# Final-tile tail of the DLRM tower: the PSUM evacuations of the top MLP are shared between ScalarE and VectorE

A Trainium2 kernel in raw Bass, reviewed for correctness before it was run.

## The reference

~~~python
import numpy as np
import jax
import jax.numpy as jnp
def _softmax(x, axis=-1):
    return jax.nn.softmax(x, axis=axis)
def _gelu(x):
    return jax.nn.gelu(x, approximate=True)
def _silu(x):
    return jax.nn.silu(x)
def _sigmoid(x):
    return jax.nn.sigmoid(x)
def _layernorm(x, axis=-1, eps=1e-05):
    m = jnp.mean(x, axis=axis, keepdims=True)
    v = jnp.var(x, axis=axis, keepdims=True)
    return (x - m) / jnp.sqrt(v + eps)
def _scatter_add(tgt, idx, src, axis=0):
    return tgt.at[idx].add(src)
def _segment_sum(src, seg, n):
    return jax.ops.segment_sum(src, seg, n)
kernel_name = 'mk_dlrm_tower_d1_rec_r8_cec4bd'
def setup_inputs(seed: int=0):
    np.random.seed(seed)
    _w = jnp.asarray
    def _rec_inputs():
        import jax
        import jax.numpy as jnp
        _tk = jax.random.key(seed)
        dense_ctx = jax.random.normal(jax.random.fold_in(_tk, 190), (2048, 16), jnp.float32)
        ids = jnp.stack([jax.random.randint(jax.random.fold_in(_tk, 200 + f), (2048,), 0, v, jnp.int32) for f, v in enumerate([1000, 12500, 1000, 1000, 1250, 12500, 125000, 1000, 1250, 12500, 1000, 1000, 1250, 1000, 12500, 12500, 1000, 1000, 12500, 1000, 1000, 1000, 1000, 1000, 1000, 12500, 12500, 12500, 1000, 1000, 1000, 1000])], axis=1)
        tbl_0 = 0.05 * jax.random.normal(jax.random.fold_in(_tk, 500 + 0), (1000, 128), jnp.float32)
        tbl_1 = 0.05 * jax.random.normal(jax.random.fold_in(_tk, 500 + 1), (12500, 128), jnp.float32)
        tbl_2 = 0.05 * jax.random.normal(jax.random.fold_in(_tk, 500 + 2), (1000, 128), jnp.float32)
        tbl_3 = 0.05 * jax.random.normal(jax.random.fold_in(_tk, 500 + 3), (1000, 128), jnp.float32)
        tbl_4 = 0.05 * jax.random.normal(jax.random.fold_in(_tk, 500 + 4), (1250, 128), jnp.float32)
        tbl_5 = 0.05 * jax.random.normal(jax.random.fold_in(_tk, 500 + 5), (12500, 128), jnp.float32)
        tbl_6 = 0.05 * jax.random.normal(jax.random.fold_in(_tk, 500 + 6), (125000, 128), jnp.float32)
        tbl_7 = 0.05 * jax.random.normal(jax.random.fold_in(_tk, 500 + 7), (1000, 128), jnp.float32)
        tbl_8 = 0.05 * jax.random.normal(jax.random.fold_in(_tk, 500 + 8), (1250, 128), jnp.float32)
        tbl_9 = 0.05 * jax.random.normal(jax.random.fold_in(_tk, 500 + 9), (12500, 128), jnp.float32)
        tbl_10 = 0.05 * jax.random.normal(jax.random.fold_in(_tk, 500 + 10), (1000, 128), jnp.float32)
        tbl_11 = 0.05 * jax.random.normal(jax.random.fold_in(_tk, 500 + 11), (1000, 128), jnp.float32)
        tbl_12 = 0.05 * jax.random.normal(jax.random.fold_in(_tk, 500 + 12), (1250, 128), jnp.float32)
        tbl_13 = 0.05 * jax.random.normal(jax.random.fold_in(_tk, 500 + 13), (1000, 128), jnp.float32)
        tbl_14 = 0.05 * jax.random.normal(jax.random.fold_in(_tk, 500 + 14), (12500, 128), jnp.float32)
        tbl_15 = 0.05 * jax.random.normal(jax.random.fold_in(_tk, 500 + 15), (12500, 128), jnp.float32)
        tbl_16 = 0.05 * jax.random.normal(jax.random.fold_in(_tk, 500 + 16), (1000, 128), jnp.float32)
        tbl_17 = 0.05 * jax.random.normal(jax.random.fold_in(_tk, 500 + 17), (1000, 128), jnp.float32)
        tbl_18 = 0.05 * jax.random.normal(jax.random.fold_in(_tk, 500 + 18), (12500, 128), jnp.float32)
        tbl_19 = 0.05 * jax.random.normal(jax.random.fold_in(_tk, 500 + 19), (1000, 128), jnp.float32)
        tbl_20 = 0.05 * jax.random.normal(jax.random.fold_in(_tk, 500 + 20), (1000, 128), jnp.float32)
        tbl_21 = 0.05 * jax.random.normal(jax.random.fold_in(_tk, 500 + 21), (1000, 128), jnp.float32)
        tbl_22 = 0.05 * jax.random.normal(jax.random.fold_in(_tk, 500 + 22), (1000, 128), jnp.float32)
        tbl_23 = 0.05 * jax.random.normal(jax.random.fold_in(_tk, 500 + 23), (1000, 128), jnp.float32)
        tbl_24 = 0.05 * jax.random.normal(jax.random.fold_in(_tk, 500 + 24), (1000, 128), jnp.float32)
        tbl_25 = 0.05 * jax.random.normal(jax.random.fold_in(_tk, 500 + 25), (12500, 128), jnp.float32)
        tbl_26 = 0.05 * jax.random.normal(jax.random.fold_in(_tk, 500 + 26), (12500, 128), jnp.float32)
        tbl_27 = 0.05 * jax.random.normal(jax.random.fold_in(_tk, 500 + 27), (12500, 128), jnp.float32)
        tbl_28 = 0.05 * jax.random.normal(jax.random.fold_in(_tk, 500 + 28), (1000, 128), jnp.float32)
        tbl_29 = 0.05 * jax.random.normal(jax.random.fold_in(_tk, 500 + 29), (1000, 128), jnp.float32)
        tbl_30 = 0.05 * jax.random.normal(jax.random.fold_in(_tk, 500 + 30), (1000, 128), jnp.float32)
        tbl_31 = 0.05 * jax.random.normal(jax.random.fold_in(_tk, 500 + 31), (1000, 128), jnp.float32)
        _rk = jax.random.fold_in(_tk, 7)
        W_top1 = 0.0441942 * jax.random.normal(jax.random.fold_in(_tk, 801), (512, 512), jnp.float32)
        W_top2 = 0.0441942 * jax.random.normal(jax.random.fold_in(_tk, 802), (512, 256), jnp.float32)
        W_top3 = 0.0625 * jax.random.normal(jax.random.fold_in(_tk, 803), (256, 1), jnp.float32)
        b_top1 = jnp.zeros((512,), jnp.float32)
        b_top2 = jnp.zeros((256,), jnp.float32)
        return (dense_ctx, ids, tbl_0, tbl_1, tbl_2, tbl_3, tbl_4, tbl_5, tbl_6, tbl_7, tbl_8, tbl_9, tbl_10, tbl_11, tbl_12, tbl_13, tbl_14, tbl_15, tbl_16, tbl_17, tbl_18, tbl_19, tbl_20, tbl_21, tbl_22, tbl_23, tbl_24, tbl_25, tbl_26, tbl_27, tbl_28, tbl_29, tbl_30, tbl_31, W_top1, b_top1, W_top2, b_top2, W_top3)
    dense_ctx, ids, tbl_0, tbl_1, tbl_2, tbl_3, tbl_4, tbl_5, tbl_6, tbl_7, tbl_8, tbl_9, tbl_10, tbl_11, tbl_12, tbl_13, tbl_14, tbl_15, tbl_16, tbl_17, tbl_18, tbl_19, tbl_20, tbl_21, tbl_22, tbl_23, tbl_24, tbl_25, tbl_26, tbl_27, tbl_28, tbl_29, tbl_30, tbl_31, W_top1, b_top1, W_top2, b_top2, W_top3 = _rec_inputs()
    def _L0_rec_setup():
        import jax, jax.numpy as jnp
        import numpy as np
        B, F, D = (2048, 32, 128)
        key = jax.random.key(seed)
        inputs = jax.random.normal(key, (B, F, D), dtype=jnp.float32)
        return {'inputs': inputs}
    _L0_rec_all = _L0_rec_setup()
    _L0_rec_in = {k: v for k, v in _L0_rec_all.items() if k in ()}
    del _L0_rec_all
    return {'dense_ctx': dense_ctx, 'ids': ids, 'tbl_0': tbl_0, 'tbl_1': tbl_1, 'tbl_2': tbl_2, 'tbl_3': tbl_3, 'tbl_4': tbl_4, 'tbl_5': tbl_5, 'tbl_6': tbl_6, 'tbl_7': tbl_7, 'tbl_8': tbl_8, 'tbl_9': tbl_9, 'tbl_10': tbl_10, 'tbl_11': tbl_11, 'tbl_12': tbl_12, 'tbl_13': tbl_13, 'tbl_14': tbl_14, 'tbl_15': tbl_15, 'tbl_16': tbl_16, 'tbl_17': tbl_17, 'tbl_18': tbl_18, 'tbl_19': tbl_19, 'tbl_20': tbl_20, 'tbl_21': tbl_21, 'tbl_22': tbl_22, 'tbl_23': tbl_23, 'tbl_24': tbl_24, 'tbl_25': tbl_25, 'tbl_26': tbl_26, 'tbl_27': tbl_27, 'tbl_28': tbl_28, 'tbl_29': tbl_29, 'tbl_30': tbl_30, 'tbl_31': tbl_31, 'W_top1': W_top1, 'b_top1': b_top1, 'W_top2': W_top2, 'b_top2': b_top2, 'W_top3': W_top3}
def reference(dense_ctx, ids, tbl_0, tbl_1, tbl_2, tbl_3, tbl_4, tbl_5, tbl_6, tbl_7, tbl_8, tbl_9, tbl_10, tbl_11, tbl_12, tbl_13, tbl_14, tbl_15, tbl_16, tbl_17, tbl_18, tbl_19, tbl_20, tbl_21, tbl_22, tbl_23, tbl_24, tbl_25, tbl_26, tbl_27, tbl_28, tbl_29, tbl_30, tbl_31, W_top1, b_top1, W_top2, b_top2, W_top3):
    import jax
    import jax.numpy as jnp
    def _L0_rec_ref(inputs):
        import jax, jax.numpy as jnp
        import numpy as np
        B, F, D = (2048, 32, 128)
        dot_products = jnp.einsum('bfd,bgd->bfg', inputs, inputs)
        num_feas = inputs.shape[1]
        iu, ju = jnp.triu_indices(num_feas, k=1)
        return dot_products[:, iu, ju]
    e = jnp.stack([tbl_0[ids[:, 0]], tbl_1[ids[:, 1]], tbl_2[ids[:, 2]], tbl_3[ids[:, 3]], tbl_4[ids[:, 4]], tbl_5[ids[:, 5]], tbl_6[ids[:, 6]], tbl_7[ids[:, 7]], tbl_8[ids[:, 8]], tbl_9[ids[:, 9]], tbl_10[ids[:, 10]], tbl_11[ids[:, 11]], tbl_12[ids[:, 12]], tbl_13[ids[:, 13]], tbl_14[ids[:, 14]], tbl_15[ids[:, 15]], tbl_16[ids[:, 16]], tbl_17[ids[:, 17]], tbl_18[ids[:, 18]], tbl_19[ids[:, 19]], tbl_20[ids[:, 20]], tbl_21[ids[:, 21]], tbl_22[ids[:, 22]], tbl_23[ids[:, 23]], tbl_24[ids[:, 24]], tbl_25[ids[:, 25]], tbl_26[ids[:, 26]], tbl_27[ids[:, 27]], tbl_28[ids[:, 28]], tbl_29[ids[:, 29]], tbl_30[ids[:, 30]], tbl_31[ids[:, 31]]], axis=1)
    z = _L0_rec_ref(e)
    z = z.reshape(z.shape[0], -1)
    h = jnp.concatenate([z, dense_ctx], axis=1)
    h = jnp.maximum(h @ W_top1 + b_top1, 0.0)
    h = jnp.maximum(h @ W_top2 + b_top2, 0.0)
    y = h @ W_top3
    return y
_drawn_inputs = setup_inputs
def setup_inputs(seed=0):
    import zlib
    import numpy as np
    out = dict(_drawn_inputs(seed))
    spreads = {'b_top1': (0.0, 0.1), 'b_top2': (0.0, 0.1)}
    factors = {}
    for name, (base, spread) in spreads.items():
        noise = np.random.default_rng([zlib.crc32(name.encode()), seed]).standard_normal(out[name].shape)
        drawn = base * np.exp(spread * noise) if base else spread * noise
        out[name] = jnp.asarray(drawn.astype(out[name].dtype))
    for name, factor in factors.items():
        out[name] = (out[name] * factor).astype(out[name].dtype)
    return out
~~~

## The kernel before

This version passed the check below.

~~~python
from contextlib import ExitStack
import concourse.bass as bass
from concourse import mybir
F32 = mybir.dt.float32
F32R = mybir.dt.float32r
I32 = mybir.dt.int32
ALU = mybir.AluOpType
ACT = mybir.ActivationFunctionType
P = 128
N_FEAT = 32
N_DENSE = 16
HALF = N_FEAT // 2
N_SEL = 12
SEL_ROWS = 1000
SEL_K = 8
SEL_P = SEL_ROWS // SEL_K
SEL_P16 = SEL_P // 16 * 16
K_HALF = SEL_K // 2
N_GATH = N_FEAT - N_SEL
CHUNK = 4
CHUNKS = [(c, min(CHUNK, N_GATH - c)) for c in range(0, N_GATH, CHUNK)]
NC = len(CHUNKS)
PAIR = 2 * P
Q = P // 4
UNITS = N_SEL // 2
UNIT_SLOTS = 2
HALF_SLOTS = 3
RAW_SLOTS = 4
SPLIT_K = 2
def feature_slots(shapes):
    small = [f for f in range(N_FEAT) if shapes[f][0] == SEL_ROWS]
    selected = small[:N_SEL]
    return selected, [f for f in range(N_FEAT) if f not in selected]
def weight_rows(slots):
    def pair(a, b):
        i, j = sorted((slots[a], slots[b]))
        return i * N_FEAT - i * (i + 1) // 2 + j - i - 1
    n_pairs = N_FEAT * (N_FEAT - 1) // 2
    rows = []
    for g in range(HALF):
        for f in range(N_FEAT):
            h = f - HALF
            if f < HALF:
                rows.append(pair(f, g + HALF))
            elif h < g:
                rows.append(pair(f, g + HALF))
            elif h > g:
                rows.append(pair(g, h))
            else:
                rows.append(n_pairs + g)
    return rows
def dlrm_tower(nc, dense, ids, ids_selected, tables_selected, tables_gathered,
               w1, b1, w2, b2, w3, identity, row_numbers, upper_mask, out):
    n_samples = ids.shape[0]
    n_tiles = n_samples // P
    n_pairs = n_tiles // 2
    last = n_pairs - 1
    h1_n, h2_n = w2.shape
    K1, K2, K3 = w1.shape[0] // P, h1_n // P, h2_n // P
    assert n_pairs >= 3 and (K1, K2, K3) == (4, 4, 2) and NC == 5 and UNITS == 6 and n_pairs >= 4
    with ExitStack() as ctx:
        def sb(name, shape, dt=F32):
            return ctx.enter_context(nc.sbuf_tensor(name, shape, dt))
        def psum(name, shape, dt=F32):
            return ctx.enter_context(nc.psum_tensor(name, shape, dt))
        def sem(name):
            return ctx.enter_context(nc.semaphore(name))
        rows_T = sb("rows_T", [P, 2, P, N_FEAT])
        table_hi = sb("table_hi", [P, N_SEL, SEL_K, P], F32R)
        table_lo = sb("table_lo", [P, N_SEL, SEL_K, P], F32R)
        gathered = sb("gathered", [P, 2, N_GATH, P])
        onehot = sb("onehot", [P, HALF_SLOTS, K_HALF, 2, PAIR], F32R)
        id_rows = sb("id_rows", [P, UNIT_SLOTS, 2, PAIR], I32)
        tile_ids = sb("tile_ids", [P, n_tiles, N_GATH], I32)
        dense_sb = sb("dense_sb", [P, n_tiles, N_DENSE])
        ident = sb("ident", [P, P])
        row_no = sb("row_no", [P, SEL_K])
        mask = sb("mask", [P, HALF, HALF], I32)
        pairs = sb("pairs", [P, 2, N_FEAT, N_FEAT])
        w1_sb = sb("w1_sb", [P, K1, h1_n])
        w2_sb = sb("w2_sb", [P, K2, h2_n])
        vectors = sb("vectors", [P, K2 + 2 * K3])
        b1_sb, b2_sb, w3_sb = vectors[:, 0:K2], vectors[:, K2:K2 + K3], vectors[:, K2 + K3:]
        x0 = sb("x0", [P, K1, PAIR])
        x1 = sb("x1", [P, K2, PAIR])
        x2 = x0[:, 0:K3, :]
        y_sb = x1[:, 0, 0:2 * Q].rearrange("p (t s) -> p t s", t=2)
        raw_slots = [pairs[:, 0, :, :].rearrange("p g f -> p (g f)"),
                     pairs[:, 1, :, :].rearrange("p g f -> p (g f)"),
                     x0[:, :, :].rearrange("p k s -> p (k s)"),
                     x1[:, :, :].rearrange("p k s -> p (k s)")]
        def raw(f):
            return raw_slots[f % RAW_SLOTS]
        sel_ps = psum("sel_ps", [P, 2, 2, PAIR])
        gram_ps = psum("gram_ps", [P, 4 * 16 * N_FEAT])
        work_ps = psum("work_ps", [P, 2, CHUNK, P])
        chunk_bank = [0, 1, 1, 0, 0, 1, 0, 1, 0, 1]
        pairs_bank = [0, 1]
        def layer_ps(bank, n):
            return work_ps[:, bank, 2 * n:2 * n + 2, :].rearrange("p a s -> p (a s)")
        def doubles():
            return gram_ps[:, :].rearrange("p (s a g) -> p s a g", a=2, g=N_FEAT)
        def singles():
            return gram_ps[:, 0:P * N_FEAT // 4].rearrange("p (s g) -> p s g", g=N_FEAT)
        row_no_in = sem("row_no_in")
        ident_in = sem("ident_in")
        consts_in = sem("consts_in")
        weights_in = sem("weights_in")
        table_in = [sem(f"table_in{f}") for f in range(N_SEL)]
        id_row_in = [sem(f"id_row_in{s}") for s in range(UNIT_SLOTS)]
        first_ids_in = sem("first_ids_in")
        tile_ids_in = sem("tile_ids_in")
        chunk_in = [[sem(f"chunk_in{b}_{c}") for c in range(NC)] for b in range(2)]
        hi_ready = sem("hi_ready")
        table_ready = sem("table_ready")
        onehot_ready = sem("onehot_ready")
        onehot_used = sem("onehot_used")
        sel_moved = sem("sel_moved")
        chunk_turned = sem("chunk_turned")
        chunk_moved = sem("chunk_moved")
        gram_done = sem("gram_done")
        gram_read = sem("gram_read")
        pairs_merged = sem("pairs_merged")
        pairs_ready = sem("pairs_ready")
        x0_done = sem("x0_done")
        x0_ready = sem("x0_ready")
        x1_done = sem("x1_done")
        x1_ready = sem("x1_ready")
        x2_done = sem("x2_done")
        x2_ready = sem("x2_ready")
        y_done = sem("y_done")
        y_ready = sem("y_ready")
        out_stored = sem("out_stored")
        def at(i, o, per_pair, more=0):
            return i * per_pair + (o * per_pair + more)
        def out_rows(first):
            return out[:, bass.ds(first, PAIR)].rearrange("o (t q s) -> (o q) t s", t=2, q=4)
        def known_first(i, o):
            return isinstance(i, int) and i + o == 0
        block = ctx.enter_context(nc.Block())
        @block.sync
        def _(sp):
            def load_id_rows(i, o, u):
                slot = u % UNIT_SLOTS
                if u >= UNIT_SLOTS:
                    sp.wait_ge(onehot_ready, at(i, o, 2 * UNITS, 2 * (u - UNIT_SLOTS + 1)))
                elif not known_first(i, o):
                    sp.wait_ge(onehot_ready, at(i, o - 1, 2 * UNITS, 2 * (u + UNITS - UNIT_SLOTS + 1)))
                rows = ids_selected[2 * u:2 * u + 2, bass.ds(at(i, o, PAIR), PAIR)]
                sp.dma_start(id_rows[:, slot, :, :], rows.unsqueeze(0).broadcast_to([P, 2, PAIR])
                             ).then_inc(id_row_in[slot], 16)
            def load_table(f):
                if f >= RAW_SLOTS:
                    sp.wait_ge(table_ready, f - RAW_SLOTS + 1)
                sp.dma_start(raw(f)[0:SEL_P16, :], tables_selected[f, 0:SEL_P16, :]).then_inc(table_in[f], 16)
                sp.dma_start(raw(f)[SEL_P16:SEL_P, :], tables_selected[f, SEL_P16:SEL_P, :]
                             ).then_inc(table_in[f], 16)
            sp.dma_start(row_no[:, :], row_numbers).then_inc(row_no_in, 16)
            load_id_rows(0, 0, 0)
            load_table(0)
            load_table(1)
            load_id_rows(0, 0, 1)
            load_table(2)
            sp.dma_start(ident[:, :], identity).then_inc(ident_in, 16)
            load_table(3)
            for u in range(2, UNITS):
                load_table(2 * u)
                load_id_rows(0, 0, u)
                load_table(2 * u + 1)
            sp.dma_start(mask[:, :, :], upper_mask).then_inc(consts_in, 16)
            for q in range(4):
                sp.dma_start(dense_sb[32 * q:32 * q + 32, :, :],
                             dense.rearrange("(t s q) k -> q s t k", s=P // 4, q=4)[q]).then_inc(consts_in, 16)
            load_id_rows(0, 1, 0)
            load_id_rows(0, 1, 1)
            for src, dst in ((w1.rearrange("(k p) n -> p k n", p=P), w1_sb[:, :, :]),
                             (w2.rearrange("(k p) n -> p k n", p=P), w2_sb[:, :, :]),
                             (w3, w3_sb[:, :]), (b1, b1_sb[:, :]), (b2, b2_sb[:, :])):
                sp.dma_start(dst, src).then_inc(weights_in, 16)
            for u in range(2, UNITS):
                load_id_rows(0, 1, u)
            with sp.Fori(0, n_pairs - 2) as i:
                for u in range(UNITS):
                    load_id_rows(i, 2, u)
            sp.wait_ge(out_stored, n_pairs * 16)
        @block.gpsimd
        def _(pool):
            for p in range(n_pairs):
                for t in range(2):
                    if p == 0 and t == 0:
                        pool.wait_ge(first_ids_in, 16)
                    elif p == 0:
                        pool.wait_ge(tile_ids_in, 16)
                    for c, (first, n) in enumerate(CHUNKS):
                        if p > 0:
                            pool.wait_ge(chunk_turned, 2 * NC * (p - 1) + NC * t + c + 1)
                        pool.nop(nofuse=True)
                        for g in range(first, first + n):
                            slot_id = tile_ids[:, 2 * p + t, g:g + 1]
                            nc.gpsimd.indirect_dma_start(
                                gathered[:, t, g, :], None, tables_gathered[g],
                                bass.IndirectOffsetOnAxis(ap=slot_id, axis=0)).then_inc(chunk_in[t][c], 16)
        @block.tensor
        def _(pe):
            def turn(i, o, cc, bank=None):
                t, c = divmod(cc, NC)
                first, n = CHUNKS[c]
                pe.wait_ge(chunk_in[t][c], at(i, o, 16 * n, 16 * n))
                first_pair = known_first(i, o)
                if bank is not None:
                    pe.wait_ge(chunk_moved, at(i, o, 2 * NC, cc))
                elif cc == 1 and not first_pair:
                    pe.wait_ge(sel_moved, at(i, o, UNITS, 2))
                elif cc in (3, 5) and not first_pair:
                    pe.wait_ge(x0_ready, at(i, o - 1, 2, 1 if cc == 3 else 2))
                elif cc in (6, 7) and not first_pair:
                    pe.wait_ge(x1_ready, at(i, o - 1, 2, cc - 5))
                elif cc >= 2:
                    earlier = max(b for b in range(cc) if chunk_bank[b] == chunk_bank[cc])
                    pe.wait_ge(chunk_moved, at(i, o, 2 * NC, earlier + 1))
                for g in range(n):
                    last_op = nc.tensor.transpose(work_ps[:, chunk_bank[cc] if bank is None else bank, g, :], gathered[:, t, first + g, :],
                                                  ident[:, :])
                last_op.then_inc(chunk_turned, 1)
            def select(i, o, u):
                for h in range(2):
                    pe.wait_ge(onehot_ready, at(i, o, 2 * UNITS, 2 * u + h + 1))
                    if h == 0 and u >= 2:
                        pe.wait_ge(sel_moved, at(i, o, UNITS, u - 1))
                    elif h == 0 and not known_first(i, o):
                        pe.wait_ge(sel_moved, at(i, o - 1, UNITS, UNITS + u - 1))
                    for e in range(2):
                        for kk in range(K_HALF):
                            k = h * K_HALF + kk
                            for part in (table_hi, table_lo):
                                last_op = nc.tensor.matmul(sel_ps[:, u % 2, e, :], part[0:SEL_P, 2 * u + e, k, :],
                                                           onehot[0:SEL_P, (2 * u + h) % HALF_SLOTS, kk, e, :],
                                                           start=(e == 0 and k == 0 and part is table_hi),
                                                           stop=(e == 1 and k == SEL_K - 1 and part is table_lo))
                    last_op.then_inc(onehot_used, 1)
            def gram_waits(i, o, t):
                pe.wait_ge(chunk_moved, at(i, o, 2 * NC, NC * (t + 1)))
                pe.wait_ge(sel_moved, at(i, o, UNITS, UNITS))
                if not (known_first(i, o) and t == 0):
                    pe.wait_ge(gram_read, at(i, o, 2, t))
            def gram_doubles(t):
                for s in range(P // 4):
                    for j in range(2):
                        rows = rows_T[:, t, 4 * s + 2 * j:4 * s + 2 * j + 2, :].rearrange("p a g -> p (a g)")
                        last_op = nc.tensor.matmul(gram_ps[64 * j:64 * j + 64, 64 * s:64 * s + 64], rows, rows,
                                                   start=True, stop=True)
                last_op.then_inc(gram_done, 1)
            def gram_singles(t, half):
                for s in range(half * P // 8, (half + 1) * P // 8):
                    for j in range(4):
                        rows = rows_T[:, t, 4 * s + j, :]
                        last_op = nc.tensor.matmul(singles()[32 * j:32 * j + 32, s, :], rows, rows,
                                                   start=True, stop=True)
                if half == 1:
                    last_op.then_inc(gram_done, 1)
            def turn_pairs(i, o, t, bank):
                pe.wait_ge(pairs_ready, at(i, o, 2, t + 1))
                for k in range(K1):
                    g = HALF + k * (P // N_FEAT)
                    last_op = nc.tensor.transpose(
                        work_ps[:, bank, k, :],
                        pairs[:, t, g:g + P // N_FEAT, :].rearrange("p g f -> p (g f)"), ident[:, :])
                last_op.then_inc(x0_done, 1)
            def layer3(i, o, bank=1):
                pe.wait_ge(x2_ready, at(i, o, 1, 1))
                for k in range(K3):
                    samples = x2[:, k, :].rearrange("p (t q s) -> p q t s", t=2, q=4)
                    for q in range(4):
                        last_op = nc.tensor.matmul(
                            work_ps[32 * q:32 * q + 32, bank, 0, 0:2 * Q].rearrange("p (t s) -> p t s", t=2),
                            w3_sb[:, k:k + 1].to_broadcast([P, 32]), samples[:, q, :, :],
                            start=(k == 0), stop=(k == K3 - 1))
                last_op.then_inc(y_done, 1)
            def layer1(i, o, m):
                for n in range(2):
                    for k in range(K1):
                        first = (2 * m + n) * P
                        last_op = nc.tensor.matmul(layer_ps(m, n), w1_sb[:, k, first:first + P],
                                                   x0[:, k, :], start=(k == 0), stop=(k == K1 - 1))
                last_op.then_inc(x1_done, 1)
            def layer2(i, o):
                pe.wait_ge(x1_ready, at(i, o, 2, 2))
                for n in range(K3):
                    for k in range(K2):
                        last_op = nc.tensor.matmul(layer_ps(0, n), w2_sb[:, k, n * P:(n + 1) * P],
                                                   x1[:, k, :], start=(k == 0), stop=(k == K2 - 1))
                last_op.then_inc(x2_done, 1)
            def to_first_gram(i, o):
                turn(i, o, 0)
                select(i, o, 2)
                turn(i, o, 1)
                pe.wait_ge(chunk_moved, at(i, o, 2 * NC, 1))
                turn_pairs(i, o - 1, 0, pairs_bank[0])
                select(i, o, 3)
                turn(i, o, 2)
                turn(i, o, 3)
                select(i, o, 4)
                pe.wait_ge(chunk_moved, at(i, o, 2 * NC, 3))
                turn_pairs(i, o - 1, 1, pairs_bank[1])
                turn(i, o, 4)
                select(i, o, 5)
                turn(i, o, 5)
                for m in range(2):
                    pe.wait_ge(chunk_moved, at(i, o, 2 * NC, 5 + m))
                    layer1(i, o - 1, m)
                gram_waits(i, o, 0)
                gram_doubles(0)
                turn(i, o, 6)
            for u in range(UNITS):
                pe.wait_ge(table_ready, 2 * u + 2)
                select(0, 0, u)
                if u == 1:
                    pe.wait_ge(ident_in, 16)
                for cc in ((), (0,), (1, 2), (3, 4), (5,), (6, 7))[u]:
                    turn(0, 0, cc)
            gram_waits(0, 0, 0)
            gram_doubles(0)
            select(0, 1, 0)
            turn(0, 0, 8)
            turn(0, 0, 9)
            select(0, 1, 1)
            gram_waits(0, 0, 1)
            gram_singles(1, 0)
            gram_singles(1, 1)
            pe.wait_ge(weights_in, 80)
            with pe.Fori(0, n_pairs - 2) as i:
                to_first_gram(i, 1)
                turn(i, 1, 7)
                select(i, 2, 0)
                turn(i, 1, 8)
                turn(i, 1, 9)
                select(i, 2, 1)
                gram_waits(i, 1, 1)
                gram_singles(1, 0)
                layer2(i, 0)
                gram_singles(1, 1)
                layer3(i, 0)
            def layer1_tile(t):
                pe.wait_ge(x0_ready, 2 * last + t + 1)
                for n in range(K2):
                    for k in range(K1):
                        last_op = nc.tensor.matmul(work_ps[:, 1 - t, n, :], w1_sb[:, k, n * P:(n + 1) * P],
                                                   x0[:, k, t * P:(t + 1) * P],
                                                   start=(k == 0), stop=(k == K1 - 1))
                last_op.then_inc(x1_done, 1)
            def layer2_tile(t):
                pe.wait_ge(x1_ready, 2 * last + t + 1)
                for n in range(K3):
                    for k in range(K2):
                        last_op = nc.tensor.matmul(work_ps[:, 1 - t, n, :], w2_sb[:, k, n * P:(n + 1) * P],
                                                   x1[:, k, t * P:(t + 1) * P],
                                                   start=(k == 0), stop=(k == K2 - 1))
                last_op.then_inc(x2_done, 1)
            def layer3_tile(t):
                pe.wait_ge(x2_ready, last + t + 1)
                for k in range(K3):
                    for q in range(4):
                        first = t * P + q * Q
                        last_op = nc.tensor.matmul(work_ps[32 * q:32 * q + 32, 1 - t, K3, 0:Q],
                                                   w3_sb[:, k:k + 1].to_broadcast([P, 32]),
                                                   x2[:, k, first:first + Q],
                                                   start=(k == 0), stop=(k == K3 - 1))
                last_op.then_inc(y_done, 1)
            to_first_gram(0, last)
            pe.wait_ge(chunk_moved, 2 * NC * last + 7)
            layer2(0, last - 1)
            turn(0, last, 7)
            layer3(0, last - 1, 0)
            pe.wait_ge(chunk_moved, 2 * NC * last + 8)
            turn_pairs(0, last, 0, 1)
            layer1_tile(0)
            pe.wait_ge(y_ready, last)
            turn(0, last, 8, 0)
            turn(0, last, 9, 0)
            gram_waits(0, last, 1)
            gram_singles(1, 0)
            layer2_tile(0)
            gram_singles(1, 1)
            layer3_tile(0)
            turn_pairs(0, last, 1, 0)
            layer1_tile(1)
            layer2_tile(1)
            layer3_tile(1)
        @block.scalar
        def _(act):
            def move_chunk(i, o, cc, bank=None):
                t, c = divmod(cc, NC)
                first, n = CHUNKS[c]
                act.wait_ge(chunk_turned, at(i, o, 2 * NC, cc + 1))
                nc.scalar.activation(
                    rows_T[:, t, :, N_SEL + first:N_SEL + first + n],
                    work_ps[:, chunk_bank[cc] if bank is None else bank, 0:n, :].rearrange("p f s -> p s f"), ACT.Copy).then_inc(chunk_moved, 1)
            def move_unit(i, o, u):
                if u == 0 and not known_first(i, o):
                    act.wait_ge(gram_done, at(i, o, 2))
                act.wait_ge(onehot_used, at(i, o, 2 * UNITS, 2 * u + 2))
                nc.scalar.activation(rows_T[:, :, :, 2 * u:2 * u + 2].rearrange("p t s e -> p (t s) e"),
                                     sel_ps[:, u % 2, :, :].rearrange("p e s -> p s e"), ACT.Copy
                                     ).then_inc(sel_moved, 1)
            def move_x0(i, o, t, bank):
                act.wait_ge(x0_done, at(i, o, 2, t + 1))
                nc.scalar.activation(
                    x0[:, :, t * P:(t + 1) * P].rearrange("p k (s q) -> p k q s", q=4),
                    work_ps[:, bank, :, :].rearrange("p k (q s) -> p k q s", q=4), ACT.Copy).then_inc(x0_ready, 1)
            def move_x1(i, o, m):
                act.wait_ge(x1_done, at(i, o, 2, m + 1))
                if m == 0 and not known_first(i, o):
                    act.wait_ge(out_stored, at(i, o, 16))
                for n in range(2 * m, 2 * m + 2):
                    last_op = nc.scalar.activation(x1[:, n, :], layer_ps(m, n % 2), ACT.Relu,
                                                   bias=b1_sb[:, n:n + 1])
                last_op.then_inc(x1_ready, 1)
            def move_x2(i, o):
                act.wait_ge(x2_done, at(i, o, 1, 1))
                for n in range(K3):
                    last_op = nc.scalar.activation(x2[:, n, :], layer_ps(0, n), ACT.Relu,
                                                   bias=b2_sb[:, n:n + 1])
                last_op.then_inc(x2_ready, 1)
            def move_y(i, o, bank=1):
                act.wait_ge(y_done, at(i, o, 1, 1))
                nc.scalar.activation(y_sb, work_ps[:, bank, 0, 0:2 * Q].rearrange("p (t s) -> p t s", t=2),
                                     ACT.Copy).then_inc(y_ready, 1)
                act.wait_ge(y_ready, at(i, o, 1, 1))
                act.dma_start(out_rows(at(i, o, PAIR)), y_sb[0:P:32, :, :]).then_inc(out_stored, 16)
            def to_first_gram(i, o):
                move_chunk(i, o, 0)
                move_unit(i, o, 2)
                move_chunk(i, o, 1)
                move_x0(i, o - 1, 0, pairs_bank[0])
                move_unit(i, o, 3)
                move_chunk(i, o, 2)
                move_chunk(i, o, 3)
                move_unit(i, o, 4)
                move_x0(i, o - 1, 1, pairs_bank[1])
                move_chunk(i, o, 4)
                move_unit(i, o, 5)
                move_chunk(i, o, 5)
                move_x1(i, o - 1, 0)
                move_x1(i, o - 1, 1)
            def step_and_next(i, o):
                to_first_gram(i, o)
                for cc in range(6, 2 * NC):
                    move_chunk(i, o, cc)
                move_x2(i, o - 1)
                move_unit(i, o + 1, 0)
                move_y(i, o - 1)
                move_unit(i, o + 1, 1)
            act.dma_start(tile_ids[:, 0, :], ids[0:P, :]).then_inc(first_ids_in, 16)
            act.dma_start(tile_ids[:, 1:, :], ids[P:, :].rearrange("(t p) g -> p t g", p=P)
                          ).then_inc(tile_ids_in, 16)
            def split_table(f):
                act.wait_ge(table_in[f], 32)
                nc.scalar.activation(table_hi[0:SEL_P, f, :, :].rearrange("p k d -> p (k d)"),
                                     raw(f)[0:SEL_P, :], ACT.Copy).then_inc(hi_ready, 1)
            split_table(0)
            split_table(1)
            for u in range(UNITS):
                if u + 1 < UNITS:
                    split_table(2 * u + 2)
                    split_table(2 * u + 3)
                move_unit(0, 0, u)
                for cc in ((), (0,), (1, 2), (3, 4), (5,), (6, 7))[u]:
                    move_chunk(0, 0, cc)
            move_chunk(0, 0, 8)
            move_chunk(0, 0, 9)
            move_unit(0, 1, 0)
            move_unit(0, 1, 1)
            act.wait_ge(weights_in, 80)
            step_and_next(0, 1)
            with act.Fori(0, n_pairs - 3) as i:
                step_and_next(i, 2)
            to_first_gram(0, last)
            move_chunk(0, last, 6)
            move_x2(0, last - 1)
            move_chunk(0, last, 7)
            move_y(0, last - 1, 0)
            def move_x1_tile(t):
                act.wait_ge(x1_done, 2 * last + t + 1)
                if t == 0:
                    act.wait_ge(out_stored, 16 * last)
                for n in range(K2):
                    last_op = nc.scalar.activation(x1[:, n, t * P:(t + 1) * P], work_ps[:, 1 - t, n, :],
                                                   ACT.Relu, bias=b1_sb[:, n:n + 1])
                last_op.then_inc(x1_ready, 1)
            def move_x2_tile(t):
                act.wait_ge(x2_done, last + t + 1)
                for n in range(K3):
                    last_op = nc.scalar.activation(x2[:, n, t * P:(t + 1) * P], work_ps[:, 1 - t, n, :],
                                                   ACT.Relu, bias=b2_sb[:, n:n + 1])
                last_op.then_inc(x2_ready, 1)
            def move_y_tile(t):
                act.wait_ge(y_done, last + t + 1)
                nc.scalar.activation(y_sb[:, t, :], work_ps[:, 1 - t, K3, 0:Q], ACT.Copy).then_inc(y_ready, 1)
            move_x0(0, last, 0, 1)
            move_x1_tile(0)
            move_chunk(0, last, 8, 0)
            move_chunk(0, last, 9, 0)
            move_x2_tile(0)
            move_y_tile(0)
            move_x0(0, last, 1, 0)
            move_x1_tile(1)
            move_x2_tile(1)
            move_y_tile(1)
            act.wait_ge(y_ready, last + 2)
            act.dma_start(out_rows(last * PAIR), y_sb[0:P:32, :, :]).then_inc(out_stored, 16)
        @block.vector
        def _(dve):
            def compare(i, o, u, halves=(0, 1)):
                slot = u % UNIT_SLOTS
                dve.wait_ge(id_row_in[slot], at(i, o, 16 * UNITS // UNIT_SLOTS, 16 * (u // UNIT_SLOTS + 1)))
                for h in halves:
                    if not (known_first(i, o) and 2 * u + h < HALF_SLOTS):
                        dve.wait_ge(onehot_used, at(i, o, 2 * UNITS, 2 * u + h - HALF_SLOTS + 1))
                    for kk in range(K_HALF):
                        k = h * K_HALF + kk
                        for e in range(2):
                            last_op = nc.vector.tensor_scalar(onehot[:, (2 * u + h) % HALF_SLOTS, kk, e, :],
                                                              id_rows[:, slot, e, :], row_no[:, k:k + 1], None,
                                                              ALU.is_equal)
                    last_op.then_inc(onehot_ready, 1)
            def turn_doubles(i, o, q):
                if q == 0:
                    dve.wait_ge(gram_done, at(i, o, 2, 1))
                quadrant = slice(32 * q, 32 * q + 32)
                last_op = nc.vector.transpose(pairs[quadrant, 0, :, :],
                                              doubles()[quadrant, :, q % 2, :].rearrange("p s g -> p g s"))
                if q == 3:
                    last_op.then_inc(gram_read, 1)
            def turn_singles(i, o):
                dve.wait_ge(gram_done, at(i, o, 2, 2))
                nc.vector.transpose(pairs[:, 1, :, :], singles().rearrange("p s g -> p g s")
                                    ).then_inc(gram_read, 1)
            def merge_pairs(i, o, t):
                dve.wait_ge(gram_read, at(i, o, 2, t + 1))
                dve.nop(nofuse=True)
                nc.vector.copy_predicated(pairs[:, t, HALF:, HALF:], mask[:, :, :], pairs[:, t, 0:HALF, 0:HALF]
                                          ).then_inc(pairs_merged, 1)
                dve.wait_ge(pairs_merged, at(i, o, 2, t + 1))
                diagonal = pairs[:, t, HALF:, :].rearrange("p g f -> p (g f)")[:, HALF::N_FEAT + 1]
                nc.vector.tensor_copy(diagonal, dense_sb[:, bass.ds(at(i, o, 2, t), 1), :].rearrange(
                    "p t k -> p (t k)")).then_inc(pairs_ready, 1)
            def split_table(f):
                dve.wait_ge(hi_ready, f + 1)
                raw_f = raw(f).rearrange("p (k d) -> p k d", d=P)
                for k in range(0, SEL_K, SPLIT_K):
                    last_op = nc.vector.tensor_tensor(
                        table_lo[0:SEL_P, f, k:k + SPLIT_K, :].rearrange("p k d -> p (k d)"),
                        raw_f[0:SEL_P, k:k + SPLIT_K, :].rearrange("p k d -> p (k d)"),
                        table_hi[0:SEL_P, f, k:k + SPLIT_K, :].rearrange("p k d -> p (k d)").bitcast(F32),
                        ALU.subtract)
                last_op.then_inc(table_ready, 1)
            def to_first_gram(i, o):
                turn_singles(i, o - 1)
                compare(i, o, 3, (1,))
                merge_pairs(i, o - 1, 1)
                compare(i, o, 4)
                compare(i, o, 5)
            def gram0_and_next(i, o):
                compare(i, o + 1, 0)
                compare(i, o + 1, 1, (0,))
                for q in range(4):
                    if q == 2 and known_first(i, o):
                        compare(i, o + 1, 1, (1,))
                    turn_doubles(i, o, q)
                if not known_first(i, o):
                    compare(i, o + 1, 1, (1,))
                merge_pairs(i, o, 0)
                compare(i, o + 1, 2)
                compare(i, o + 1, 3, (0,))
            dve.wait_ge(row_no_in, 16)
            compare(0, 0, 0)
            split_table(0)
            split_table(1)
            compare(0, 0, 1, (0,))
            split_table(2)
            compare(0, 0, 1, (1,))
            split_table(3)
            for u in range(2, UNITS):
                compare(0, 0, u, (0,))
                split_table(2 * u)
                split_table(2 * u + 1)
                compare(0, 0, u, (1,))
            dve.wait_ge(consts_in, 80)
            gram0_and_next(0, 0)
            with dve.Fori(0, n_pairs - 2) as i:
                to_first_gram(i, 1)
                gram0_and_next(i, 1)
            to_first_gram(0, last)
            for q in range(4):
                turn_doubles(0, last, q)
            merge_pairs(0, last, 0)
            turn_singles(0, last)
            merge_pairs(0, last, 1)
def kernel(**inputs):
    import numpy as np
    import concourse.bacc as bacc
    from concourse.bass_utils import run_bass_kernel_spmd
    tables = [np.asarray(inputs[f"tbl_{f}"]) for f in range(N_FEAT)]
    selected, gathered = feature_slots([t.shape for t in tables])
    ids = np.asarray(inputs["ids"])
    arrays = {
        "dense": np.asarray(inputs["dense_ctx"]),
        "ids": ids[:, gathered],
        "ids_selected": ids[:, selected].T,
        "tables_selected": np.stack([tables[f].reshape(SEL_P, SEL_K * P) for f in selected]),
        **{f"table_{f}": tables[f] for f in gathered},
        "w1": np.asarray(inputs["W_top1"])[weight_rows(selected + gathered)],
        "b1": np.asarray(inputs["b_top1"]).reshape(-1, P).T,
        "w2": np.asarray(inputs["W_top2"]),
        "b2": np.asarray(inputs["b_top2"]).reshape(-1, P).T,
        "w3": np.asarray(inputs["W_top3"]).reshape(-1, P).T,
        "identity": np.eye(P, dtype=np.float32),
        "row_numbers": np.arange(P * SEL_K, dtype=np.float32).reshape(P, SEL_K),
        "upper_mask": np.tile(np.triu(np.ones((HALF, HALF), np.int32), 1), (P, 1, 1)),
    }
    arrays = {name: np.ascontiguousarray(a) for name, a in arrays.items()}
    nc = bacc.Bacc("TRN2", target_bir_lowering=False, num_devices=1)
    dram = {name: nc.dram_tensor(name, a.shape, mybir.dt.from_np(a.dtype), kind="ExternalInput").ap()
            for name, a in arrays.items()}
    n_samples = ids.shape[0]
    out = nc.dram_tensor("out", (1, n_samples), F32, kind="ExternalOutput").ap()
    dlrm_tower(nc, dram["dense"], dram["ids"], dram["ids_selected"], dram["tables_selected"],
               [dram[f"table_{f}"] for f in gathered], dram["w1"], dram["b1"], dram["w2"], dram["b2"],
               dram["w3"], dram["identity"], dram["row_numbers"], dram["upper_mask"], out)
    result = run_bass_kernel_spmd(nc, [arrays], core_ids=[0])
    return result.results[0]["out"].reshape(n_samples, 1)
~~~

## The change

In the last tile nothing is left to overlap with, so the chain of transpose, layer 1, layer 2 and layer 3 waits on ScalarE for every PSUM evacuation. The change gives half of each evacuation (`x0`, `x1`, `x2` of tile 1) to VectorE, which is idle after its last `merge_pairs`. Bias and ReLU on VectorE become one `tensor_scalar` with add and max. Three new semaphores tell TensorE when the VectorE halves are ready, so the two engines work side by side and the tail gets shorter.

~~~diff
--- before.py
+++ after.py
@@ -130,8 +130,11 @@
         x2_ready = sem("x2_ready")
         y_done = sem("y_done")
         y_ready = sem("y_ready")
         out_stored = sem("out_stored")
+        x0_half_ready = sem("x0_half_ready")
+        x1_half_ready = sem("x1_half_ready")
+        x2_half_ready = sem("x2_half_ready")
         def at(i, o, per_pair, more=0):
             return i * per_pair + (o * per_pair + more)
         def out_rows(first):
             return out[:, bass.ds(first, PAIR)].rearrange("o (t q s) -> (o q) t s", t=2, q=4)
@@ -341,24 +344,30 @@
                 gram_singles(1, 1)
                 layer3(i, 0)
             def layer1_tile(t):
                 pe.wait_ge(x0_ready, 2 * last + t + 1)
+                if t == 1:
+                    pe.wait_ge(x0_half_ready, 1)
                 for n in range(K2):
                     for k in range(K1):
                         last_op = nc.tensor.matmul(work_ps[:, 1 - t, n, :], w1_sb[:, k, n * P:(n + 1) * P],
                                                    x0[:, k, t * P:(t + 1) * P],
                                                    start=(k == 0), stop=(k == K1 - 1))
                 last_op.then_inc(x1_done, 1)
             def layer2_tile(t):
                 pe.wait_ge(x1_ready, 2 * last + t + 1)
+                if t == 1:
+                    pe.wait_ge(x1_half_ready, 1)
                 for n in range(K3):
                     for k in range(K2):
                         last_op = nc.tensor.matmul(work_ps[:, 1 - t, n, :], w2_sb[:, k, n * P:(n + 1) * P],
                                                    x1[:, k, t * P:(t + 1) * P],
                                                    start=(k == 0), stop=(k == K2 - 1))
                 last_op.then_inc(x2_done, 1)
             def layer3_tile(t):
                 pe.wait_ge(x2_ready, last + t + 1)
+                if t == 1:
+                    pe.wait_ge(x2_half_ready, 1)
                 for k in range(K3):
                     for q in range(4):
                         first = t * P + q * Q
                         last_op = nc.tensor.matmul(work_ps[32 * q:32 * q + 32, 1 - t, K3, 0:Q],
@@ -478,19 +487,25 @@
             move_chunk(0, last, 6)
             move_x2(0, last - 1)
             move_chunk(0, last, 7)
             move_y(0, last - 1, 0)
+            def move_x0_half():
+                act.wait_ge(x0_done, 2 * last + 2)
+                nc.scalar.activation(
+                    x0[:, 0:K1 // 2, P:].rearrange("p k (s q) -> p k q s", q=4),
+                    work_ps[:, 0, 0:K1 // 2, :].rearrange("p k (q s) -> p k q s", q=4), ACT.Copy
+                    ).then_inc(x0_ready, 1)
             def move_x1_tile(t):
                 act.wait_ge(x1_done, 2 * last + t + 1)
                 if t == 0:
                     act.wait_ge(out_stored, 16 * last)
-                for n in range(K2):
+                for n in range(K2 if t == 0 else K2 // 2):
                     last_op = nc.scalar.activation(x1[:, n, t * P:(t + 1) * P], work_ps[:, 1 - t, n, :],
                                                    ACT.Relu, bias=b1_sb[:, n:n + 1])
                 last_op.then_inc(x1_ready, 1)
             def move_x2_tile(t):
                 act.wait_ge(x2_done, last + t + 1)
-                for n in range(K3):
+                for n in range(K3 if t == 0 else K3 // 2):
                     last_op = nc.scalar.activation(x2[:, n, t * P:(t + 1) * P], work_ps[:, 1 - t, n, :],
                                                    ACT.Relu, bias=b2_sb[:, n:n + 1])
                 last_op.then_inc(x2_ready, 1)
             def move_y_tile(t):
@@ -501,9 +516,9 @@
             move_chunk(0, last, 8, 0)
             move_chunk(0, last, 9, 0)
             move_x2_tile(0)
             move_y_tile(0)
-            move_x0(0, last, 1, 0)
+            move_x0_half()
             move_x1_tile(1)
             move_x2_tile(1)
             move_y_tile(1)
             act.wait_ge(y_ready, last + 2)
@@ -595,8 +610,22 @@
                 turn_doubles(0, last, q)
             merge_pairs(0, last, 0)
             turn_singles(0, last)
             merge_pairs(0, last, 1)
+            dve.wait_ge(x0_done, 2 * last + 2)
+            nc.vector.tensor_copy(x0[:, K1 // 2:, P:].rearrange("p k (s q) -> p k q s", q=4),
+                                  work_ps[:, 0, K1 // 2:, :].rearrange("p k (q s) -> p k q s", q=4)
+                                  ).then_inc(x0_half_ready, 1)
+            dve.wait_ge(x1_done, 2 * last + 2)
+            for n in range(K2 // 2, K2):
+                last_op = nc.vector.tensor_scalar(x1[:, n, P:], work_ps[:, 0, n, :], b1_sb[:, n:n + 1], 0.0,
+                                                  ALU.add, ALU.max)
+            last_op.then_inc(x1_half_ready, 1)
+            dve.wait_ge(x2_done, last + 2)
+            for n in range(K3 // 2, K3):
+                last_op = nc.vector.tensor_scalar(x2[:, n, P:], work_ps[:, 0, n, :], b2_sb[:, n:n + 1], 0.0,
+                                                  ALU.add, ALU.max)
+            last_op.then_inc(x2_half_ready, 1)
 def kernel(**inputs):
     import numpy as np
     import concourse.bacc as bacc
     from concourse.bass_utils import run_bass_kernel_spmd
~~~

## The check

The check is the build for the chip, then a run in the instruction-level simulator with its race detector on. The run must end, and the outputs must be finite and agree with the reference within bounds. The ways it can end:

A. it passes
B. a data race: two accesses to the same memory (SBUF, PSUM or DRAM) that nothing orders, a PSUM bank conflict among them
C. a semaphore race: a wait that different increments can meet, or an increment or clear that is not ordered with a wait and can change what the wait sees
D. deadlock or hang: instructions wait on each other for ever, whether the build finds the cycle, the simulator stops, or the run times out
E. NaN or inf turns up in an output or on the way
F. wrong values: finite, but they differ from the reference by more than the check allows
G. a read of memory that was never written or still holds another tile's data, or an access out of bounds
H. the build refuses the kernel: no space, an operand or instruction that the hardware rules do not allow, or a check of the builder such as low-precision accumulation
I. the chip stops the program with an error

## The review, before the run

**PSUM banks (least trusted place).** `work_ps` is `[P, 2, CHUNK, P]` in fp32. One index of its second dimension is 4·128·4 = 2048 bytes, exactly one bank. `sel_ps` takes 2 banks, `gram_ps` 4 and `work_ps` 2, which fills all eight, so `work_ps[:, 0, ...]` is a single physical bank.

In the tail, `move_x0_half` reads `work_ps[:, 0, 0:K1 // 2, :]` on ScalarE, columns 0–255. VectorE reads `work_ps[:, 0, K1 // 2:, :]`, columns 256–511 of the same bank, on all 128 partitions. Both start on `wait_ge(x0_done, 2 * last + 2)`, and no semaphore orders one after the other.

The pattern repeats twice:
- Layer 1: ScalarE reads slots 0–1 and VectorE slots 2–3 of bank 0, both after `x1_done` reaches `2 * last + 2`.
- Layer 2: ScalarE reads slot 0 and VectorE slot 1 of bank 0, both after `x2_done` reaches `last + 2`.

The bytes are disjoint and both sides only read, so a byte-level view sees no race. The Trainium skill's page "PSUM — Partial Sum Buffer" says otherwise for the chip. Two engines on one bank and quadrant collide even when both read and the columns differ, and colliding reads return wrong data.

The version before never did this. ScalarE alone read `sel_ps` and `work_ps`, and VectorE alone read `gram_ps`. Every TensorE write to a `work_ps` bank waited for that bank's previous reader: `turn` cc 3 and 5 on `x0_ready`, cc 6 and 7 on `x1_ready`, `layer1` on `chunk_moved`. The old kernel therefore does not show whether the detector tolerates two readers in one bank.

**TensorE reuse of bank 0.** `layer1_tile(1)` waits for `x0_ready` and `x0_half_ready` before overwriting the bank. `layer2_tile(1)` and `layer3_tile(1)` do the same with the `x1` and `x2` pairs. TensorE against both readers is closed.

**Semaphore counts.** `x0_ready` still ends at 2·last+2, because `move_x0_half` increments it once. `x1_ready` still gets one increment per tile and `x2_ready` ends at last+2. Each new semaphore gets one VectorE increment and one wait of 1. `x1_done` totals 2·last from the pairs plus 2 from the tiles, and `x2_done` totals last+2, so the VectorE waits can be met only by the final increments. The total is 53 semaphores. Safe.

**Deadlock.** VectorE enters the tail after `merge_pairs(0, last, 1)`, which releases `turn_pairs(0, last, 1, 0)`. Each later wait depends on TensorE work that needs only earlier VectorE increments and ScalarE increments that follow earlier TensorE work. There is no cycle.

**SBUF hazards.**
- VectorE writes `x0[:, 2:4, 128:256]`. Earlier readers on TensorE precede `x0_done` in order, and the earlier ScalarE writer is ordered through `x0_ready`.
- `x2` aliases `x0[:, 0:2, :]`. VectorE's write to `x2[:, 1, P:]` comes after `x2_done`, which follows `layer1_tile(1)`'s read of those bytes.
- `y_sb` lies in `x1[:, 0, 0:64]`, and VectorE writes only `x1[:, 2:4, 128:]`.
- `b1_sb` and `b2_sb`: VectorE never waits for `weights_in`, but TensorE waited for 80 before any `layer1` work, so `x1_done` and `x2_done` carry the order.

**Operands, layout and numerics.** Each VectorE instruction has one PSUM input and fp32 throughout. The copy has three free dimensions, and its two sides match the old `move_x0` for the upper two blocks. `ALU.add` then `ALU.max` with 0.0 equals the biased ReLU. Every column of `x0`, `x1` and `x2` for tile 1 is written by exactly one engine. Safe.

**Conclusion.** The data flow is right. What stays open is unordered access to one PSUM bank by two engines, three times over. A detector that follows the hardware's bank rule reports it at the first pair, the `x0` halves. If it compares only bytes, or excuses two reads, the run passes.

Chances: A 0.30, B 0.61, C 0.01, D 0.01, E 0.01, F 0.02, G 0.01, H 0.02, I 0.01.

Forecast: B

## The result

The version failed with a data race.

~~~text
PsumBankConflict: PSUM bank conflict (core 0): Activation READ(work_ps) and the earlier DVE READ(work_ps) both use PSUM bank 6, partitions 0-31, and nothing orders them: the earlier instruction is DVE instruction #889 and engine Activation is only synchronized with DVE instructions through #888. Two engines may not access one 2048-byte PSUM bank within the same 32-partition quadrant at the same time, reads included and whether or not their bytes overlap (here partitions 0-127 on DVE and 0-127 on Activation): the bank is one single-ported RAM per partition and the hardware does not arbitrate. On trn2 the NEFF runs to completion and NRT reports TRAINIUM_NC_ERROR_TYPE_PSUM_COLLISION (NRT_EXEC_COMPLETED_WITH_ERR, code 1004), a colliding read can return corrupted data and a colliding Activation or DVE write is mostly dropped; measured for every pairing of a PE write, an Activation read or write and a DVE read or write in one block, clean across quadrants and across banks. Order the two with a semaphore wait, or put them on different banks. (neuron-cc's scheduler fences such pairs, in a pass concourse does not run; Tile serializes the accesses to each PSUM bank.)
Prior Instruction I-3789 : DVE TensorCopy wait:S[x0_done]>=16 out=[dt.float32@x0_set+640:[[1024, 128], [256, 2], [1, 4], [4, 32]]] in=[dt.float32@work_ps_set+256:[[1024, 128], [1, 256]]]  update:S[x0_half_ready]++1
Current Instruction I-3252 : ACT Activation wait:S[x0_done]>=16 out=[dt.float32@x0_set+128:[[1024, 128], [256, 2], [1, 4], [4, 32]]] in=[dt.float32@work_ps_set:[[1024, 128], [1, 256]], 0, 1, 0] func=ActivationFunctionType.Copy  update:S[x0_ready]++1
~~~

## The repair

A later version passed the same check. Against the failing version:

~~~diff
--- before.py
+++ after.py
@@ -98,6 +98,9 @@
         pairs_bank = [0, 1]
         def layer_ps(bank, n):
             return work_ps[:, bank, 2 * n:2 * n + 2, :].rearrange("p a s -> p (a s)")
+        end_ps = gram_ps[:, 2 * 512:3 * 512].rearrange("p (n s) -> p n s", s=P)
+        def tile_ps(t, n, halves=2):
+            return end_ps[:, n - halves, :] if t == 1 and n >= halves else work_ps[:, 1 - t, n, :]
         def doubles():
             return gram_ps[:, :].rearrange("p (s a g) -> p s a g", a=2, g=N_FEAT)
         def singles():
@@ -343,13 +346,20 @@
                 layer2(i, 0)
                 gram_singles(1, 1)
                 layer3(i, 0)
+            def turn_last_pairs():
+                pe.wait_ge(pairs_ready, 2 * last + 2)
+                for k in range(K1):
+                    g = HALF + k * (P // N_FEAT)
+                    last_op = nc.tensor.transpose(
+                        tile_ps(1, k), pairs[:, 1, g:g + P // N_FEAT, :].rearrange("p g f -> p (g f)"), ident[:, :])
+                last_op.then_inc(x0_done, 1)
             def layer1_tile(t):
                 pe.wait_ge(x0_ready, 2 * last + t + 1)
                 if t == 1:
                     pe.wait_ge(x0_half_ready, 1)
                 for n in range(K2):
                     for k in range(K1):
-                        last_op = nc.tensor.matmul(work_ps[:, 1 - t, n, :], w1_sb[:, k, n * P:(n + 1) * P],
+                        last_op = nc.tensor.matmul(tile_ps(t, n), w1_sb[:, k, n * P:(n + 1) * P],
                                                    x0[:, k, t * P:(t + 1) * P],
                                                    start=(k == 0), stop=(k == K1 - 1))
                 last_op.then_inc(x1_done, 1)
@@ -359,7 +369,7 @@
                     pe.wait_ge(x1_half_ready, 1)
                 for n in range(K3):
                     for k in range(K2):
-                        last_op = nc.tensor.matmul(work_ps[:, 1 - t, n, :], w2_sb[:, k, n * P:(n + 1) * P],
+                        last_op = nc.tensor.matmul(tile_ps(t, n, 1), w2_sb[:, k, n * P:(n + 1) * P],
                                                    x1[:, k, t * P:(t + 1) * P],
                                                    start=(k == 0), stop=(k == K2 - 1))
                 last_op.then_inc(x2_done, 1)
@@ -391,7 +401,7 @@
             layer2_tile(0)
             gram_singles(1, 1)
             layer3_tile(0)
-            turn_pairs(0, last, 1, 0)
+            turn_last_pairs()
             layer1_tile(1)
             layer2_tile(1)
             layer3_tile(1)
@@ -613,16 +623,16 @@
             merge_pairs(0, last, 1)
             dve.wait_ge(x0_done, 2 * last + 2)
             nc.vector.tensor_copy(x0[:, K1 // 2:, P:].rearrange("p k (s q) -> p k q s", q=4),
-                                  work_ps[:, 0, K1 // 2:, :].rearrange("p k (q s) -> p k q s", q=4)
+                                  end_ps[:, 0:K1 // 2, :].rearrange("p k (q s) -> p k q s", q=4)
                                   ).then_inc(x0_half_ready, 1)
             dve.wait_ge(x1_done, 2 * last + 2)
             for n in range(K2 // 2, K2):
-                last_op = nc.vector.tensor_scalar(x1[:, n, P:], work_ps[:, 0, n, :], b1_sb[:, n:n + 1], 0.0,
+                last_op = nc.vector.tensor_scalar(x1[:, n, P:], tile_ps(1, n), b1_sb[:, n:n + 1], 0.0,
                                                   ALU.add, ALU.max)
             last_op.then_inc(x1_half_ready, 1)
             dve.wait_ge(x2_done, last + 2)
             for n in range(K3 // 2, K3):
-                last_op = nc.vector.tensor_scalar(x2[:, n, P:], work_ps[:, 0, n, :], b2_sb[:, n:n + 1], 0.0,
+                last_op = nc.vector.tensor_scalar(x2[:, n, P:], tile_ps(1, n, 1), b2_sb[:, n:n + 1], 0.0,
                                                   ALU.add, ALU.max)
             last_op.then_inc(x2_half_ready, 1)
 def kernel(**inputs):
~~~

## Which parts matter

Each of these was run through the same check:

- only the part of the repair at lines 101 to 101 (from `def doubles():`) of the failing version: failed with a data race, as before
- the repair without its part at lines 352 to 362 (from `last_op = nc.tensor.matmul(work_ps[:, 1 - t, n, :], w1_sb[:, k, n * P:`) of the failing version: gave wrong values ("output 0 (2048, 1): relative error 3.585e-01 (under 2e-2 is asked for); farthest at (1981, 0): 0.4511723518371582 for 0.10872294753789902")
- the repair without its part at lines 394 to 394 (from `turn_pairs(0, last, 1, 0)`) of the failing version: gave wrong values ("output 0 (2048, 1): relative error 1.442e-01 (under 2e-2 is asked for); farthest at (2027, 0): 0.05137074366211891 for 0.21880869567394257")
- the repair without its part at lines 616 to 616 (from `work_ps[:, 0, K1 // 2:, :].rearrange("p k (q s) -> p k q s", q=4)`) of the failing version: failed with a data race, as before
- the repair without its part at lines 620 to 625 (from `last_op = nc.vector.tensor_scalar(x1[:, n, P:], work_ps[:, 0, n, :], b`) of the failing version: failed with a data race, as before

## Why

**The fault.** `work_ps` is `[P, 2, CHUNK, P]` in fp32, so one index of its second dimension holds 4 × 128 × 4 = 2048 bytes, one whole PSUM bank. `sel_ps` takes two banks and `gram_ps` four. That agrees with the tool's "PSUM bank 6" for `work_ps[:, 0, ...]`.

The change gives each half of the evacuation to a different engine, but both halves stay in that bank. ScalarE reads `work_ps[:, 0, 0:K1 // 2, :]`, columns 0 to 255. VectorE reads `work_ps[:, 0, K1 // 2:, :]`, columns 256 to 511, printed as `work_ps_set+256`. Both cover all 128 partitions.

With 2048 samples there are 16 tiles and 8 pairs, so `last` is 7. Both instructions wait for `x0_done` to reach 2 × 7 + 2 = 16. The last increment comes from `turn_pairs(0, last, 1, 0)` on TensorE and releases both engines at once.

At its read, the latest VectorE progress that ScalarE knows of is the `pairs_ready` increment that TensorE waited for before the transposes. That is consistent with the tool's "only synchronized with DVE instructions through #888". The copy itself is #889, and nothing orders it against ScalarE's read.

The same layout recurs in layer 1 (slots 0–1 against 2–3) and layer 2 (slot 0 against 1). The tool stopped at the first pair.

**The repair.** `end_ps` is columns 1024 to 1535 of `gram_ps`, its third bank. It is free by then. The last gram goes through `singles()`, which uses only columns 0 to 1023. The last `turn_doubles` reads, which do cover that bank, precede `merge_pairs(0, last, 1)`, whose `pairs_ready` `turn_last_pairs` waits for. `tile_ps` sends the VectorE half of tile 1 there, and ScalarE keeps bank 6. `x0_half_ready` and `x1_half_ready` still stop TensorE from overwriting `end_ps` too early, and `x2_half_ready` still holds `layer3_tile(1)` until VectorE's half of `x2` is written.

This cures the fault, because no bank has two readers any more. It does not merely quiet the check.

**What the runs of parts show.**
- The definitions of `end_ps` and `tile_ps` alone still race; they move no access.
- Leaving VectorE's `x0` copy on `work_ps` still races. Leaving its two groups of `tensor_scalar` there also races, so moving the `x0` copy alone was not enough. That run does not separate layer 1 from layer 2.
- Leaving the two matmul lines on `work_ps` gives wrong values. VectorE then reads `end_ps` while TensorE writes elsewhere, so by the code it finds the transposes left there.
- Leaving the call `turn_pairs(0, last, 1, 0)` also gives wrong values. The `x0` copy then reads `end_ps` before any tail result is in it.

Both worst errors, at samples 1981 and 2027, lie in the last tile, samples 1920 to 2047. The reads remove the race and the writes must follow them, so producer and consumer have to move together. No part of the repair is unrelated.

Ordering the two readers with a semaphore, as the tool suggests, would also satisfy the rule but would give up the overlap; not run.

## On a chip

Yes, it could do harm: the Trainium skill's page "PSUM — Partial Sum Buffer" reports that ScalarE and VectorE reads of one bank and quadrant, disjoint columns included, raise a collision error when they overlap in time, with status 1004 and mostly wrong data for the readers. The tool message names the same collision and status, and says a colliding read can return corrupted data. This kernel itself was not run on a chip.

## The review in hindsight

The review was right. The deciding step was to turn the tile shape into bytes ("2048 bytes, exactly one bank") and then see that both engines start on `wait_ge(x0_done, 2 * last + 2)` with no order between them. It set the bank rule above byte overlap and above the fact that both accesses are reads.

It also named the `x0` halves as the first report, which is what the tool printed, and listed the layer 1 and layer 2 pairs. The run that left the `tensor_scalar` reads on `work_ps` confirms that the danger goes beyond the first pair.

The 0.30 left on a pass rested on one open point, whether the detector compares only bytes or excuses two reads. The code could not settle that, since the earlier kernel had no such pair. The parts it called safe, namely semaphore totals, SBUF aliases and operand layout, are not contradicted by any run. No real flaw shows.

## What to carry to other kernels

When work on a PSUM tile is split between ScalarE and VectorE, compute the bank of each half in bytes: accesses to disjoint columns of one 2048-byte bank in the same 32-partition quadrant still conflict when nothing orders them, two reads included. Two waits on the same semaphore value release both engines together and order nothing between them. When one half moves to another bank, move the TensorE writes and the reads together, because the runs with only one side moved gave either the race or wrong values. Before borrowing a bank, check that its last reader is ordered before the new writer.
